# A change to a kernel

A Trainium2 kernel in Tile. Each change is traced through the code before it is run; then its result is given, and at the end why.

## The inputs

The reference program's inputs, by name, type and shape:

~~~text
x: float32 [32, 512, 256]
adj: float32 [512, 512]
L0_gnn_W1: float32 [512, 256]
L0_gnn_b1: float32 [256]
L0_gnn_W2: float32 [256, 1]
L0_gnn_b2: float32 [1]
L0_gnn_Wa: float32 [256, 256]
L0_gnn_ba: float32 [256]
L0_gnn_Wm: float32 [256, 256]
L0_gnn_bm: float32 [256]
L0_gnn_beta1: float32 []
L0_gnn_beta2: float32 []
L0_gnn_beta3: float32 []
L1_gnn_W: float32 [256, 256]
L1_gnn_b: float32 [256]
L2_gnn_W1: float32 [256, 256]
L2_gnn_W2: float32 [256]
L2_gnn_b2: float32 [1]
L2_gnn_bias2: float32 [256]
L3_gnn_W1: float32 [512, 256]
L3_gnn_b1: float32 [256]
L3_gnn_W2: float32 [256, 1]
L3_gnn_b2: float32 [1]
L3_gnn_Wa: float32 [256, 256]
L3_gnn_ba: float32 [256]
L3_gnn_Wm: float32 [256, 256]
L3_gnn_bm: float32 [256]
L3_gnn_beta1: float32 []
L3_gnn_beta2: float32 []
L3_gnn_beta3: float32 []
~~~

## The kernel

This version passes the check below. Lines that stand in the diff are not repeated here, as marked.

~~~python
from contextlib import ExitStack
import concourse.bass as bass
import concourse.tile as tile
from concourse import mybir
# ... lines 5 to 10 stand in the diff
PSUM = bass.MemoryType.PSUM
P = 128
N = 512
D = 256
# ... lines 15 to 127 stand in the diff
            ks = slice(kc * P, (kc + 1) * P)
            pu = psum()
            mm(nc, pu, [(w["W1"][:, c, ks], hT[:, c, :]) for c in range(DC)])
            nc.scalar.activation(puT[:, kc, :], pu, AF.Identity, bias=w["b1"][:, kc, :])
            pv = psum()
            mm(nc, pv, [(w["W1"][:, DC + c, ks], hT[:, c, :]) for c in range(DC)])
            nc.vector.tensor_copy(pvT[:, kc, :], pv)
# ... lines 135 to 146 stand in the diff
                    for j in range(P // G):
                        u = uc * P + j * G + t
                        scalar = puT[:, kc, u : u + 1]
                        if turn % 3 == 2:
                            nc.scalar.activation(hid[:, j, :], pvT[:, kc, :], AF.Relu, bias=scalar)
                        else:
                            nc.vector.tensor_scalar(hid[:, j, :], pvT[:, kc, :], scalar, 0.0, ALU.add, ALU.max)
                        turn += 1
                    for j in range(P // G):
                        nc.tensor.matmul(
                            s[j * G : (j + 1) * G, :],
                            w["slide"][:, kc, G - 1 - t : 2 * G - 1 - t],
                            hid[:, j, :],
                            start=(t == 0 and kc == 0),
# ... lines 161 to 167 stand in the diff
            mm(nc, pa, [(h[:, r, c * P : (c + 1) * P], SA[:, r, :]) for r in range(NC)])
            nc.vector.tensor_copy(aT[:, c, :], pa)
        for vc in range(NC):
            vs = slice(vc * P, (vc + 1) * P)
            pz = psum(D)
            mm(
                nc,
# ... lines 175 to 262 stand in the diff
    + [f"L0_gnn_{n}" for n in _GNN]
    + ["L1_gnn_W", "L1_gnn_b", "L2_gnn_W1", "L2_gnn_W2", "L2_gnn_b2", "L2_gnn_bias2"]
    + [f"L3_gnn_{n}" for n in _GNN]
)
_OUT = ((32, 512, 256), "float32")
def kernel(**inputs):
    import numpy as _np
    import concourse.bacc as _bacc
    import concourse.tile as _tile
    from concourse import mybir as _mybir
    from concourse.bass_utils import run_bass_kernel_spmd as _run
    nc = _bacc.Bacc("TRN2", target_bir_lowering=False, num_devices=1)
    arrays, args = {}, {}
    for name in _INS:
        v = _np.ascontiguousarray(_np.atleast_1d(inputs[name]))
        arrays[f"in_{name}_dram"] = v
        args[name] = nc.dram_tensor(f"in_{name}_dram", v.shape, _mybir.dt.from_np(v.dtype), kind="ExternalInput").ap()
    shape, dtype = _OUT
    out = nc.dram_tensor("out_0_dram", shape, _mybir.dt.from_np(_np.dtype(dtype)), kind="ExternalOutput").ap()
    with _tile.TileContext(nc) as tc:
        adj_seq_kernel(tc, args, out)
    r = _run(nc, [arrays], core_ids=[0])
    return r.results[0]["out_0_dram"]
~~~

## The check

Each version is built for the chip and then run in the instruction-level simulator with its race detector on. The run must end, and the outputs must be finite and agree with the reference within bounds. A version can fail by a data race, a semaphore race, a deadlock, NaN or inf, wrong values, a read of memory that it has not written, or a refusal by the build. The simulator fills memory that was never written with NaN and refuses most reads of bytes that still belong to an earlier tile. Tile gives a tile its slot at its first write; tiles of one tag take their slots in the order in which the code first writes them, while other ready work may be reordered; a deadlock over slots is found when the kernel is built. The race detector takes semaphore waits and drains, with what follows from them, as order. Queue order serves between TensorE's matmuls and transposes, except in the row-tile case below; on another engine it does not order a compute instruction's write after an earlier compute instruction's read, whatever the distance. It also counts as data races, when nothing orders them, two engines on one PSUM bank and 32-partition quadrant, reads included; two matmuls from different row tiles of one tiling mode into one bank and quadrant; and two Pool instructions in which different Q7 cores both read or both write the same 16 partitions, the cores being counted from each operand's start partition. A wait on an engine's compute instruction covers its earlier compute instructions. Most reads of SBUF or PSUM bytes last written under another tensor's name are refused, padding included.

## Change 1, to the kernel above

~~~diff
--- before.py
+++ after.py
@@ -5,6 +5,7 @@
 from concourse.masks import make_identity
 from concourse._compat import with_exitstack
 F32 = mybir.dt.float32
+I32 = mybir.dt.int32
 AF = mybir.ActivationFunctionType
 ALU = mybir.AluOpType
 AX = mybir.AxisListType
@@ -15,113 +16,491 @@
 NC = N // P
 DC = D // P
 G = 32
-PER_ITER = 2
+PER_ITER = 8
+H = P // 2
+def full(uc, vc):
+    return 3 if uc == vc else 2
+def blocks(uc):
+    found, chunks, at = [], [], 0
+    for a in range(0, NC, 2):
+        na, nb = full(uc, a), full(uc, a + 1)
+        found.append((a, at, na * P + H))
+        found.append((a + 1, at + na * P + H, nb * P + H))
+        chunks += [(a, None)] * na + [(a, a + 1)] + [(a + 1, None)] * nb
+        at += (na + nb + 1) * P
+    return found, chunks
+EC = len(blocks(0)[1])
+W = EC * P
 def mm(nc, out, pairs):
     for n, (lhsT, rhs) in enumerate(pairs):
         nc.tensor.matmul(out, lhsT, rhs, start=(n == 0), stop=(n == len(pairs) - 1))
+class Model:
+    def __init__(self, ctx, tc, a):
+        nc = self.nc = tc.nc
+        self.tc, self.a = tc, a
+        const = self.const = ctx.enter_context(tc.tile_pool(name="const", bufs=1))
+        self.ident = const.tile([P, P], F32, name="ident")
+        make_identity(nc, self.ident)
+        self.ones_row = const.tile([1, P], F32, name="ones_row")
+        nc.vector.memset(self.ones_row, 1.0)
+        self.adj = const.tile([P, NC, N], F32, name="adj")
+        for c in range(NC):
+            nc.sync.dma_start(self.adj[:, c, :], a["adj"][c * P : (c + 1) * P, :])
+        with tc.tile_pool(name="temp", bufs=1) as self.temp:
+            self.g0 = self.gnn_weights("L0_gnn")
+            self.g3 = self.gnn_weights("L3_gnn")
+        self.others()
+    def bcast(self, name, n, pool=None):
+        t = (pool or self.const).tile([P, n], F32, name=f"bc_{name}")
+        self.nc.gpsimd.dma_start(t, self.a[name].partition_broadcast(P))
+        return t
+    def load(self, name, shape, view, pool=None):
+        t = (pool or self.const).tile(shape, F32, name=f"w_{name}")
+        self.nc.scalar.dma_start(t, view)
+        return t
+    def column(self, name):
+        t = self.const.tile([P, DC, 1], F32, name=f"col_{name}")
+        self.nc.gpsimd.dma_start(t, self.a[name].rearrange("(c p o) -> p c o", p=P, o=1))
+        return t
+    def gnn_weights(self, L):
+        nc, a, const = self.nc, self.a, self.const
+        w = {"L": L}
+        w["W1"] = self.load(f"{L}_W1", [P, 2 * DC, D], a[f"{L}_W1"].rearrange("(c p) k -> p c k", p=P))
+        w["b1bc"] = self.bcast(f"{L}_b1", D)
+        w["W2bc"] = const.tile([P, D], F32, name=f"{L}_W2bc")
+        nc.gpsimd.dma_start(w["W2bc"], a[f"{L}_W2"].rearrange("k o -> (k o)").partition_broadcast(P))
+        w["b2"] = self.bcast(f"{L}_b2", 1)
+        w["nb2"] = const.tile([P, 1], F32, name=f"{L}_nb2")
+        nc.vector.tensor_scalar(w["nb2"], w["b2"], -1.0, None, ALU.mult)
+        beta = {n: self.bcast(f"{L}_beta{n}", 1) for n in (1, 2, 3)}
+        w["beta1"] = beta[1]
+        w["bcol"] = const.tile([P, DC, 1], F32, name=f"{L}_bcol")
+        w["bbc"] = const.tile([P, D], F32, name=f"{L}_bbc")
+        for key, n, bias in (("Wa", 2, "ba"), ("Wm", 3, "bm")):
+            t = self.load(f"{L}_{key}", [P, DC, D], a[f"{L}_{key}"].rearrange("(c p) e -> p c e", p=P))
+            nc.vector.tensor_scalar(t, t, beta[n], None, ALU.mult)
+            w[key] = t
+            col, bc = self.column(f"{L}_{bias}"), self.bcast(f"{L}_{bias}", D, self.temp)
+            if n == 2:
+                nc.vector.tensor_scalar(w["bcol"], col, beta[n], None, ALU.mult)
+                nc.vector.tensor_scalar(w["bbc"], bc, beta[n], None, ALU.mult)
+            else:
+                nc.vector.scalar_tensor_tensor(w["bcol"], col, beta[n], w["bcol"], ALU.mult, ALU.add)
+                nc.vector.scalar_tensor_tensor(w["bbc"], bc, beta[n], w["bbc"], ALU.mult, ALU.add)
+        return w
+    def others(self):
+        nc, a, const = self.nc, self.a, self.const
+        self.b_1 = self.column("L1_gnn_b")
+        w2 = self.column("L2_gnn_W2")
+        b2 = self.bcast("L2_gnn_b2", 1)
+        self.bias2 = self.column("L2_gnn_bias2")
+        self.twob2 = const.tile([P, 1], F32, name="twob2")
+        nc.vector.tensor_scalar(self.twob2, b2, 2.0, None, ALU.mult)
+        self.WT_1 = const.tile([P, DC, D], F32, name="WT_1")
+        self.WT_2 = const.tile([P, DC, D + 1], F32, name="WT_2")
+        self.q_bc = const.tile([P, DC, P], F32, name="q_bc")
+        self.adjT_dram = self.tc.dram_tile([P, NC, N], F32, name="adjT_dram")
+        with self.tc.tile_pool(name="prep", bufs=2, space=PSUM) as prep, self.tc.tile_pool(name="raw", bufs=1) as raw:
+            adjT = raw.tile([P, NC, N], F32, name="adjT")
+            W1_1 = self.load("L1_gnn_W", [P, DC, D], a["L1_gnn_W"].rearrange("(c p) d -> p c d", p=P), raw)
+            W1_2 = self.load("L2_gnn_W1", [P, DC, D], a["L2_gnn_W1"].rearrange("(c p) i -> p c i", p=P), raw)
+            for c in range(NC):
+                pt = prep.tile([P, N], F32, name="pt")
+                for r in range(NC):
+                    nc.tensor.transpose(pt[:, r * P : (r + 1) * P], self.adj[:, r, c * P : (c + 1) * P], self.ident)
+                nc.vector.tensor_copy(adjT[:, c, :], pt)
+            nc.sync.dma_start(self.adjT_dram, adjT)
+            for src, dst in ((W1_1, self.WT_1), (W1_2, self.WT_2)):
+                for c in range(DC):
+                    pt = prep.tile([P, N], F32, name="pt")
+                    for r in range(DC):
+                        nc.tensor.transpose(pt[:, r * P : (r + 1) * P], src[:, r, c * P : (c + 1) * P], self.ident)
+                    nc.vector.tensor_copy(dst[:, c, 0:D], pt[:, 0:D])
+            for c in range(DC):
+                pq = prep.tile([P, 1], F32, name="pq")
+                mm(nc, pq, [(W1_2[:, r, c * P : (c + 1) * P], w2[:, r, :]) for r in range(DC)])
+                nc.vector.tensor_copy(self.WT_2[:, c, D : D + 1], pq)
+                nc.vector.tensor_copy(self.q_bc[:, c, :], self.WT_2[:, c, D : D + 1].to_broadcast([P, P]))
+class Counts:
+    def __init__(self, m):
+        nc, tc, const = m.nc, m.tc, m.const
+        self.count = const.tile([P, NC, NC], F32, name="count")
+        self.before = const.tile([P, P], F32, name="before")
+        self.excess = const.tile([1, 1], I32, name="excess")
+        nc.gpsimd.memset(self.before, 1.0)
+        nc.gpsimd.affine_select(self.before, self.before, [[1, P]], ALU.is_gt, 0.0, 0, -1)
+        with tc.tile_pool(name="c_sb", bufs=2) as sb, tc.tile_pool(name="c_ps", bufs=1, space=PSUM) as ps:
+            ones_col = sb.tile([P, 1], F32, name="ones_col")
+            nc.vector.memset(ones_col, 1.0)
+            caps = sb.tile([1, NC, NC], F32, name="caps")
+            for uc in range(NC):
+                for vc, _, width in blocks(uc)[0]:
+                    nc.gpsimd.memset(caps[:, uc, vc : vc + 1], float(width))
+            for c in range(NC):
+                mask = sb.tile([P, N], F32, name="mask")
+                nc.vector.tensor_scalar(mask, m.adj[:, c, :], 0.0, None, ALU.not_equal)
+                nc.vector.tensor_reduce(self.count[:, c, :], mask.rearrange("p (c v) -> p c v", c=NC), AX.X, ALU.add)
+            flat = "p a b -> p (a b)"
+            pc = ps.tile([1, NC * NC], F32, name="pc")
+            nc.tensor.matmul(pc, ones_col, self.count.rearrange(flat), start=True, stop=True)
+            over = sb.tile([1, NC * NC], F32, name="over")
+            nc.vector.tensor_tensor(over, pc, caps.rearrange(flat), ALU.subtract)
+            most = sb.tile([1, 1], F32, name="most")
+            nc.vector.tensor_reduce(most, over, AX.X, ALU.max)
+            nc.vector.tensor_copy(self.excess, most)
+class Edges:
+    def __init__(self, ctx, m, counts):
+        nc, tc = m.nc, m.tc
+        const = ctx.enter_context(tc.tile_pool(name="edges", bufs=1))
+        self.GU = const.tile([P, NC, W], F32, name="GU")
+        self.GV = const.tile([P, NC, W], F32, name="GV")
+        self.GUT = const.tile([P, NC, EC, P], F32, name="GUT")
+        self.GVA = const.tile([P, NC, EC, P], F32, name="GVA")
+        before, count = counts.before, counts.count
+        with ExitStack() as sub:
+            one = sub.enter_context(tc.tile_pool(name="e_one", bufs=1))
+            tmp = sub.enter_context(tc.tile_pool(name="e_tmp", bufs=2))
+            ps = sub.enter_context(tc.tile_pool(name="e_ps", bufs=8, space=PSUM))
+            def psum():
+                return ps.tile([P, N], F32, name="e_pst", tag="e_pst")
+            col = one.tile([P, W + 1], F32, name="col")
+            nc.gpsimd.iota(col, [[1, W + 1]], 0, 0, allow_small_or_imprecise_dtypes=True)
+            row = one.tile([P, EC], F32, name="row")
+            nc.gpsimd.iota(row, [[P, EC]], 1, 1, allow_small_or_imprecise_dtypes=True)
+            base = one.tile([1, NC, N], F32, name="base")
+            offset = one.tile([P, NC, NC], F32, name="offset")
+            for uc in range(NC):
+                for vc, at, width in blocks(uc)[0]:
+                    nc.gpsimd.memset(offset[:, uc, vc : vc + 1], float(at))
+                    nc.gpsimd.memset(base[:, uc, vc * P : (vc + 1) * P], float(at + 1))
+            maskT = one.tile([P, NC, N], F32, name="maskT")
+            nc.sync.dma_start(maskT, m.adjT_dram)
+            for c in range(NC):
+                nc.vector.tensor_scalar(maskT[:, c, :], maskT[:, c, :], 0.0, None, ALU.not_equal)
+            first = one.tile([P, NC, NC], F32, name="first")
+            end = one.tile([P, NC, NC], F32, name="end")
+            flat = "p a b -> p (a b)"
+            pf = psum()
+            nc.tensor.matmul(pf[:, 0 : NC * NC], before, count.rearrange(flat), start=True, stop=True)
+            nc.vector.tensor_tensor(first.rearrange(flat), pf[:, 0 : NC * NC], offset.rearrange(flat), ALU.add)
+            nc.vector.tensor_tensor(end, first, count, ALU.add)
+            for uc in range(NC):
+                found, chunks = blocks(uc)
+                slot = tmp.tile([P, N], F32, name="slot")
+                pp = psum()
+                for vc in range(NC):
+                    vs = slice(vc * P, (vc + 1) * P)
+                    pairs = [
+                        (before, count[:, uc, vc : vc + 1].to_broadcast([P, P])),
+                        (m.ones_row, base[:, uc, vs]),
+                        (maskT[:, vc, uc * P : (uc + 1) * P], before),
+                    ]
+                    mm(nc, pp[:, vs], pairs)
+                nc.vector.scalar_tensor_tensor(slot, m.adj[:, uc, :], 0.0, pp, ALU.not_equal, ALU.mult)
+                for vc, at, width in found:
+                    cols = slice(at, at + width)
+                    t = tmp.tile([P, 4 * P], F32, name="from_first")
+                    nc.vector.tensor_scalar(t[:, 0:width], col[:, cols], first[:, uc, vc : vc + 1], None, ALU.is_ge)
+                    nc.vector.scalar_tensor_tensor(
+                        self.GU[:, uc, cols], col[:, cols], end[:, uc, vc : vc + 1], t[:, 0:width], ALU.is_lt, ALU.mult
+                    )
+                    pv = psum()
+                    nc.tensor.matmul(
+                        pv[:, 0:width], slot[:, vc * P : (vc + 1) * P], self.GU[:, uc, cols], start=True, stop=True
+                    )
+                    nc.vector.tensor_tensor(
+                        self.GV[:, uc, cols], pv[:, 0:width], col[:, at + 1 : at + width + 1], ALU.is_equal
+                    )
+                for c0 in range(0, EC, NC):
+                    n = min(NC, EC - c0)
+                    pt, pe, pa = psum(), psum(), psum()
+                    for k in range(n):
+                        c, ks = c0 + k, slice(k * P, (k + 1) * P)
+                        gu = self.GU[:, uc, c * P : (c + 1) * P]
+                        nc.tensor.transpose(pt[:, ks], gu, m.ident)
+                        va, vb = chunks[c]
+                        for out, src in ((pe, slot), (pa, m.adj[:, uc, :])):
+                            if vb is None:
+                                nc.tensor.matmul(out[:, ks], gu, src[:, va * P : (va + 1) * P], start=True, stop=True)
+                            else:
+                                for h, v in ((0, va), (1, vb)):
+                                    nc.tensor.matmul(
+                                        out[h * H : (h + 1) * H, ks],
+                                        gu[:, h * H : (h + 1) * H],
+                                        src[:, v * P : (v + 1) * P],
+                                        start=True,
+                                        stop=True,
+                                    )
+                    nc.scalar.copy(self.GUT[:, uc, c0 : c0 + n, :], pt[:, 0 : n * P].rearrange("p (c u) -> p c u", c=n))
+                    is_at = tmp.tile([P, NC, P], F32, name="is_at")
+                    nc.vector.tensor_tensor(
+                        is_at[:, 0:n, :],
+                        pe[:, 0 : n * P].rearrange("p (c v) -> p c v", c=n),
+                        row[:, c0 : c0 + n].unsqueeze(2).to_broadcast([P, n, P]),
+                        ALU.is_equal,
+                    )
+                    nc.vector.tensor_tensor(
+                        self.GVA[:, uc, c0 : c0 + n, :],
+                        pa[:, 0 : n * P].rearrange("p (c v) -> p c v", c=n),
+                        is_at[:, 0:n, :],
+                        ALU.mult,
+                    )
+class Gnn:
+    def __init__(self, m, e, w, act, small, gat, ps):
+        self.m, self.e, self.w = m, e, w
+        self.act, self.small, self.gat, self.ps = act, small, gat, ps
+    def psum(self):
+        return self.ps.tile([P, N], F32, name="pst", tag="pst")
+    def start(self, h, hT):
+        nc, m, w = self.m.nc, self.m, self.w
+        self.puv = self.act.tile([P, NC, 2 * D], F32, name="puv")
+        self.hWa = self.act.tile([P, NC, D], F32, name="hWa")
+        self.mhT = self.act.tile([P, DC, N], F32, name="mhT")
+        for c in range(NC):
+            cs = slice(c * P, (c + 1) * P)
+            pp = self.psum()
+            mm(nc, pp, [(hT[:, d, cs], w["W1"][:, d :: DC, :]) for d in range(DC)])
+            nc.vector.tensor_tensor(self.puv[:, c, 0:D], pp[:, 0:D], w["b1bc"], ALU.add)
+            nc.scalar.copy(self.puv[:, c, D:], pp[:, D:])
+        for c in range(0, NC, 2):
+            pp = self.psum()
+            for k in range(2):
+                cs = slice((c + k) * P, (c + k + 1) * P)
+                mm(nc, pp[:, k * D : (k + 1) * D], [(hT[:, d, cs], w["Wa"][:, d, :]) for d in range(DC)])
+            nc.scalar.copy(self.hWa[:, c : c + 2, :], pp.rearrange("p (c d) -> p c d", c=2))
+        for c in range(DC):
+            pm = self.psum()
+            mm(nc, pm, [(h[:, r, c * P : (c + 1) * P], m.adj[:, r, :]) for r in range(NC)])
+            nc.vector.tensor_tensor(self.mhT[:, c, :], pm, hT[:, c, :], ALU.mult)
+    def gather(self, uc, s, S):
+        nc, e, w, puv = self.m.nc, self.e, self.w, self.puv
+        _, chunks = blocks(uc)
+        for c0 in range(0, EC, 2):
+            n = min(2, EC - c0)
+            pg = self.gat.tile([P, 2, D], F32, name="pg")
+            for k in range(n):
+                c = c0 + k
+                gu, gv = (g[:, uc, c * P : (c + 1) * P] for g in (e.GU, e.GV))
+                va, vb = chunks[c]
+                ends = [(slice(0, P), va)] if vb is None else [(slice(0, H), va), (slice(H, P), vb)]
+                for r, v in ends:
+                    nc.tensor.matmul(pg[r, k, :], gv[:, r], puv[:, v, D:], start=True, stop=False, skip_group_check=True)
+                nc.tensor.matmul(pg[:, k, :], gu, puv[:, uc, 0:D], start=False, stop=True, skip_group_check=True)
+            for k in range(n):
+                junk = self.small.tile([P, D], F32, name="junk")
+                at = s[:, uc, c0 + k : c0 + k + 1]
+                nc.vector.scalar_tensor_tensor(junk, pg[:, k, :], 0.0, w["W2bc"], ALU.max, ALU.mult, accum_out=at)
+        nc.scalar.activation(S[:, uc, :], s[:, uc, :], AF.Exp, bias=w["nb2"], scale=-1.0)
+        nc.vector.tensor_scalar(S[:, uc, :], S[:, uc, :], 1.0, None, ALU.add)
+        nc.vector.reciprocal(S[:, uc, :], S[:, uc, :])
+    def scatter(self, uc, S, SA):
+        nc, e = self.m.nc, self.e
+        _, chunks = blocks(uc)
+        ge = self.small.tile([P, EC, P], F32, name="ge")
+        nc.gpsimd.tensor_tensor(ge, e.GVA[:, uc, :, :], S[:, uc, :].unsqueeze(2).to_broadcast([P, EC, P]), ALU.mult)
+        pa = self.psum()
+        for vc in range(NC):
+            parts = [(c, slice(0, P)) for c, vs in enumerate(chunks) if vs == (vc, None)]
+            parts += [(c, slice(0, H)) for c, vs in enumerate(chunks) if vs[1] and vs[0] == vc]
+            parts += [(c, slice(H, P)) for c, vs in enumerate(chunks) if vs[1] == vc]
+            mm(nc, pa[:, vc * P : (vc + 1) * P], [(e.GUT[r, uc, c, :], ge[r, c, :]) for c, r in parts])
+        sa = self.act.tile([P, N], F32, name="SA", bufs=6)
+        nc.scalar.copy(sa, pa)
+        SA.append(sa)
+    def edges(self):
+        s = self.small.tile([P, NC, EC], F32, name="s")
+        S = self.small.tile([P, NC, EC], F32, name="S")
+        SA = []
+        for uc in range(NC):
+            self.gather(uc, s, S)
+            if uc:
+                self.scatter(uc - 1, S, SA)
+        self.scatter(NC - 1, S, SA)
+        return SA
+def pools(ctx, tc, names):
+    return [ctx.enter_context(tc.tile_pool(name=n, bufs=b, space=s)) if s else ctx.enter_context(tc.tile_pool(name=n, bufs=b)) for n, b, s in names]
+def by_node(t):
+    return t.rearrange("p (c d) -> p c d", c=NC)
 @with_exitstack
-def adj_seq_kernel(ctx: ExitStack, tc: tile.TileContext, a: dict, out: bass.AP):
-    nc = tc.nc
-    x = a["x"]
-    B = x.shape[0]
-    const = ctx.enter_context(tc.tile_pool(name="const", bufs=1))
-    ident = const.tile([P, P], F32, name="ident")
-    make_identity(nc, ident)
-    ones_row = const.tile([1, P], F32, name="ones_row")
-    nc.vector.memset(ones_row, 1.0)
-    adj = const.tile([P, NC, N], F32, name="adj")
-    for c in range(NC):
-        nc.sync.dma_start(adj[:, c, :], a["adj"][c * P : (c + 1) * P, :])
-    adjT = const.tile([P, NC, N], F32, name="adjT")
-    def bcast(name, n):
-        t = const.tile([P, n], F32, name=f"bc_{name}")
-        nc.gpsimd.dma_start(t, a[name].partition_broadcast(P))
-        return t
-    def load(name, shape, view):
-        t = const.tile(shape, F32, name=f"w_{name}")
-        nc.scalar.dma_start(t, view)
-        return t
-    def row(name):
-        t = const.tile([1, D], F32, name=f"row_{name}")
-        nc.gpsimd.dma_start(t, a[name].partition_broadcast(1))
-        return t
-    def prepare_gnn(L):
-        w = {}
-        w["W1"] = load(f"{L}_W1", [P, 2 * DC, D], a[f"{L}_W1"].rearrange("(c p) k -> p c k", p=P))
-        b1 = const.tile([P, DC, 1], F32, name=f"{L}_b1c")
-        nc.gpsimd.dma_start(b1, a[f"{L}_b1"].rearrange("(c p o) -> p c o", p=P, o=1))
-        w["b1"] = b1
-        slide = const.tile([P, DC, 2 * G - 1], F32, name=f"{L}_slide")
+def layer0(ctx, m, e, xr, zs, B):
+    nc, tc, w = m.nc, m.tc, m.g0
+    act, small, gat, ps = pools(ctx, tc, [("act0", 2, None), ("small0", 2, None), ("gat0", 3, PSUM), ("ps0", 5, PSUM)])
+    def one(i):
+        g = Gnn(m, e, w, act, small, gat, ps)
+        h = act.tile([P, NC, D], F32, name="h")
+        nc.sync.dma_start(h, xr[i].rearrange("b p c d -> p (b c) d"))
+        hT = act.tile([P, DC, N], F32, name="hT")
+        for c in range(DC):
+            pt = g.psum()
+            for r in range(NC):
+                nc.tensor.transpose(pt[:, r * P : (r + 1) * P], h[:, r, c * P : (c + 1) * P], m.ident)
+            nc.scalar.copy(hT[:, c, :], pt)
+        g.start(h, hT)
+        SA = g.edges()
+        for c in range(DC):
+            cs = slice(c * P, (c + 1) * P)
+            pz = g.psum()
+            pairs = [(w["Wm"][:, d, cs], g.mhT[:, d, :]) for d in range(DC)]
+            mm(nc, pz, pairs + [(g.hWa[:, r, cs], SA[r]) for r in range(NC)])
+            nc.scalar.activation(hT[:, c, :], hT[:, c, :], AF.Identity, bias=w["bcol"][:, c, :], scale=w["beta1"])
+            nc.vector.tensor_tensor(hT[:, c, :], hT[:, c, :], pz, ALU.add)
+        nc.sync.dma_start(zs[i].rearrange("b p c n -> p (b c) n"), hT)
+    with tc.For_i(0, B, PER_ITER) as i:
+        for k in range(PER_ITER):
+            one(bass.ds(i + k, 1))
+@with_exitstack
+def layers12(ctx, m, zs, x2s, x2Ts, B):
+    nc, tc = m.nc, m.tc
+    act, small, ps = pools(ctx, tc, [("act1", 2, None), ("small1", 2, None), ("ps1", 8, PSUM)])
+    adjT = ctx.enter_context(tc.tile_pool(name="adjT1", bufs=1)).tile([P, NC, N], F32, name="adjT")
+    nc.sync.dma_start(adjT, m.adjT_dram)
+    def psum():
+        return ps.tile([P, N], F32, name="pst", tag="pst")
+    def one(i):
+        zT = act.tile([P, DC, N], F32, name="zT")
+        nc.sync.dma_start(zT, zs[i].rearrange("b p c n -> p (b c) n"))
+        zW = act.tile([P, NC, D], F32, name="zW")
+        for c in range(0, NC, 2):
+            pw = psum()
+            for k in range(2):
+                cs = slice((c + k) * P, (c + k + 1) * P)
+                mm(nc, pw[:, k * D : (k + 1) * D], [(zT[:, d, cs], m.WT_1[:, d, :]) for d in range(DC)])
+            nc.scalar.copy(zW[:, c : c + 2, :], pw.rearrange("p (c d) -> p c d", c=2))
+        yT = act.tile([P, DC, N], F32, name="yT")
+        for c in range(DC):
+            py = psum()
+            mm(nc, py, [(zW[:, r, c * P : (c + 1) * P], adjT[:, r, :]) for r in range(NC)])
+            nc.scalar.activation(yT[:, c, :], py, AF.Relu, bias=m.b_1[:, c, :])
+            nc.vector.tensor_tensor(yT[:, c, :], yT[:, c, :], zT[:, c, :], ALU.add)
+        f1 = small.tile([P, N], F32, name="f1")
+        pf = psum()
+        mm(nc, pf, [(m.q_bc[:, c, :], yT[:, c, :]) for c in range(DC)])
+        nc.scalar.copy(f1, pf)
+        feats = act.tile([P, NC, D], F32, name="feats")
+        fcol = small.tile([P, NC, 1], F32, name="fcol")
+        for c in range(NC):
+            pn = psum()
+            mm(nc, pn[:, 0 : D + 1], [(yT[:, r, c * P : (c + 1) * P], m.WT_2[:, r, :]) for r in range(DC)])
+            nc.scalar.copy(feats[:, c, :], pn[:, 0:D])
+            nc.vector.tensor_scalar(fcol[:, c, :], pn[:, D : D + 1], m.twob2, None, ALU.add)
+        eT = act.tile([P, NC, N], F32, name="eT")
+        for ic in range(NC):
+            t = small.tile([P, N], F32, name="logit")
+            nc.vector.tensor_scalar(t, f1, fcol[:, ic, :], None, ALU.add)
+            nc.vector.scalar_tensor_tensor(t, t, 0.01, t, ALU.mult, ALU.max)
+            mx = small.tile([P, 1], F32, name="mx")
+            nc.vector.tensor_tensor_reduce(t, t, m.adj[:, ic, :], 1.0, -3.0e38, ALU.add, ALU.max, mx)
+            nmx = small.tile([P, 1], F32, name="nmx")
+            nc.vector.tensor_scalar(nmx, mx, -1.0, None, ALU.mult)
+            total = small.tile([P, 1], F32, name="total")
+            ex = small.tile([P, N], F32, name="ex")
+            nc.scalar.activation(ex, t, AF.Exp, bias=nmx, accum_out=total)
+            rs = small.tile([P, 1], F32, name="rs")
+            nc.vector.reciprocal(rs, total)
+            scale = small.tile([P, P], F32, name="scale")
+            nc.vector.tensor_scalar(scale, m.ident, rs, None, ALU.mult)
+            pt = psum()
+            for jc in range(NC):
+                js = slice(jc * P, (jc + 1) * P)
+                nc.tensor.matmul(pt[:, js], ex[:, js], scale, start=True, stop=True)
+            nc.scalar.copy(eT[:, :, ic * P : (ic + 1) * P], pt.rearrange("p (j i) -> p j i", j=NC))
+        x2 = act.tile([P, NC, D], F32, name="x2")
+        for c in range(DC):
+            cs = slice(c * P, (c + 1) * P)
+            pv = psum()
+            mm(nc, pv, [(feats[:, jc, cs], eT[:, jc, :]) for jc in range(NC)])
+            nc.vector.scalar_tensor_tensor(yT[:, c, :], pv, m.bias2[:, c, :], yT[:, c, :], ALU.add, ALU.add)
+        for c in range(0, NC, 2):
+            pt = psum()
+            for k in range(2):
+                for d in range(DC):
+                    at = k * D + d * P
+                    nc.tensor.transpose(pt[:, at : at + P], yT[:, d, (c + k) * P : (c + k + 1) * P], m.ident)
+            nc.scalar.copy(x2[:, c : c + 2, :], pt.rearrange("p (c d) -> p c d", c=2))
+        nc.sync.dma_start(x2Ts[i].rearrange("b p c n -> p (b c) n"), yT)
+        nc.sync.dma_start(x2s[i].rearrange("b p c d -> p (b c) d"), x2)
+    with tc.For_i(0, B, PER_ITER) as i:
+        for k in range(PER_ITER):
+            one(bass.ds(i + k, 1))
+@with_exitstack
+def layer3(ctx, m, e, x2s, x2Ts, outr, B):
+    nc, tc, w = m.nc, m.tc, m.g3
+    act, small, gat, ps = pools(ctx, tc, [("act3", 2, None), ("small3", 2, None), ("gat3", 3, PSUM), ("ps3", 5, PSUM)])
+    def one(i):
+        g = Gnn(m, e, w, act, small, gat, ps)
+        h = act.tile([P, NC, D], F32, name="h")
+        nc.sync.dma_start(h, x2s[i].rearrange("b p c d -> p (b c) d"))
+        hT = act.tile([P, DC, N], F32, name="hT")
+        nc.scalar.dma_start(hT, x2Ts[i].rearrange("b p c n -> p (b c) n"))
+        g.start(h, hT)
+        for c in range(NC):
+            nc.vector.scalar_tensor_tensor(h[:, c, :], h[:, c, :], w["beta1"], w["bbc"], ALU.mult, ALU.add)
+        SA = g.edges()
+        o = act.tile([P, NC, D], F32, name="o")
+        for c in range(0, NC, 2):
+            pz = g.psum()
+            for k in range(2):
+                cs = slice((c + k) * P, (c + k + 1) * P)
+                pairs = [(g.mhT[:, d, cs], w["Wm"][:, d, :]) for d in range(DC)]
+                mm(nc, pz[:, k * D : (k + 1) * D], pairs + [(SA[r][:, cs], g.hWa[:, r, :]) for r in range(NC)])
+            nc.vector.tensor_tensor(o[:, c : c + 2, :], pz.rearrange("p (c d) -> p c d", c=2), h[:, c : c + 2, :], ALU.add)
+        nc.sync.dma_start(outr[i].rearrange("b p c d -> p (b c) d"), o)
+    with tc.For_i(0, B, PER_ITER) as i:
+        for k in range(PER_ITER):
+            one(bass.ds(i + k, 1))
+@with_exitstack
+def sparse_path(ctx, m, counts, xr, outr, B):
+    e = Edges(ctx, m, counts)
+    dram = ctx.enter_context(m.tc.tile_pool(name="dram", bufs=1, space=bass.MemoryType.DRAM))
+    zs = dram.tile([B, P, DC, N], F32, name="zs")
+    x2s = dram.tile([B, P, NC, D], F32, name="x2s")
+    x2Ts = dram.tile([B, P, DC, N], F32, name="x2Ts")
+    layer0(m, e, xr, zs, B)
+    layers12(m, zs, x2s, x2Ts, B)
+    layer3(m, e, x2s, x2Ts, outr, B)
+@with_exitstack
+def dense_path(ctx, m, xr, outr, B):
+    nc, tc, a = m.nc, m.tc, m.a
+    keep = ctx.enter_context(tc.tile_pool(name="keep", bufs=1))
+    act = ctx.enter_context(tc.tile_pool(name="dact", bufs=1))
+    hidp = ctx.enter_context(tc.tile_pool(name="hid", bufs=4))
+    small = ctx.enter_context(tc.tile_pool(name="dsmall", bufs=2))
+    ps_s = ctx.enter_context(tc.tile_pool(name="ps_s", bufs=2, space=PSUM))
+    ps = ctx.enter_context(tc.tile_pool(name="dps", bufs=5, space=PSUM))
+    def psum(n=N):
+        t = ps.tile([P, N], F32, name="dpst", tag="dpst")
+        return t[:, 0:n]
+    adjT = keep.tile([P, NC, N], F32, name="adjT")
+    nc.sync.dma_start(adjT, m.adjT_dram)
+    weights = []
+    for w in (m.g0, m.g3):
+        w = dict(w)
+        L = w["L"]
+        slide = keep.tile([P, DC, 2 * G - 1], F32, name=f"{L}_slide")
         nc.vector.memset(slide, 0.0)
-        w2 = const.tile([P, DC, 1], F32, name=f"{L}_w2")
+        w2 = keep.tile([P, DC, 1], F32, name=f"{L}_w2")
         nc.gpsimd.dma_start(w2, a[f"{L}_W2"].rearrange("(c p) o -> p c o", p=P))
         nc.vector.tensor_copy(slide[:, :, G - 1 : G], w2)
         w["slide"] = slide
-        w["b2"] = bcast(f"{L}_b2", 1)
-        beta = {n: bcast(f"{L}_beta{n}", 1) for n in (1, 2, 3)}
-        w["beta1"] = beta[1]
-        brow = const.tile([1, D], F32, name=f"{L}_brow")
-        for key, n, bias in (("Wa", 2, "ba"), ("Wm", 3, "bm")):
-            t = load(f"{L}_{key}", [P, DC, D], a[f"{L}_{key}"].rearrange("(c p) e -> p c e", p=P))
-            nc.vector.tensor_scalar(t, t, beta[n], None, ALU.mult)
-            w[key] = t
-            r = row(f"{L}_{bias}")
-            if n == 2:
-                nc.vector.tensor_scalar(brow, r, beta[n][0:1, :], None, ALU.mult)
-            else:
-                nc.vector.scalar_tensor_tensor(brow, r, beta[n][0:1, :], brow, ALU.mult, ALU.add)
-        w["brow"] = brow
-        return w
-    g0 = prepare_gnn("L0_gnn")
-    g3 = prepare_gnn("L3_gnn")
-    W1_1 = load("L1_gnn_W", [P, DC, D], a["L1_gnn_W"].rearrange("(c p) d -> p c d", p=P))
-    b_1 = row("L1_gnn_b")
-    W1_2 = load("L2_gnn_W1", [P, DC, D], a["L2_gnn_W1"].rearrange("(c p) i -> p c i", p=P))
-    w2_2 = const.tile([P, DC, 1], F32, name="w2_2")
-    nc.gpsimd.dma_start(w2_2, a["L2_gnn_W2"].rearrange("(c p o) -> p c o", p=P, o=1))
-    b2_2 = bcast("L2_gnn_b2", 1)
-    bias2 = bcast("L2_gnn_bias2", D)
-    twob2 = const.tile([P, 1], F32, name="twob2")
-    nc.vector.tensor_scalar(twob2, b2_2, 2.0, None, ALU.mult)
-    WT_1 = const.tile([P, DC, D], F32, name="WT_1")
-    WT_2 = const.tile([P, DC, D + 1], F32, name="WT_2")
-    q_bc = const.tile([P, DC, P], F32, name="q_bc")
-    with tc.tile_pool(name="prep", bufs=2, space=PSUM) as prep:
-        for c in range(NC):
-            pt = prep.tile([P, N], F32, name="pt")
-            for r in range(NC):
-                nc.tensor.transpose(pt[:, r * P : (r + 1) * P], adj[:, r, c * P : (c + 1) * P], ident)
-            nc.vector.tensor_copy(adjT[:, c, :], pt)
-        for src, dst in ((W1_1, WT_1), (W1_2, WT_2)):
-            for c in range(DC):
-                pt = prep.tile([P, N], F32, name="pt")
-                for r in range(DC):
-                    nc.tensor.transpose(pt[:, r * P : (r + 1) * P], src[:, r, c * P : (c + 1) * P], ident)
-                nc.vector.tensor_copy(dst[:, c, 0:D], pt[:, 0:D])
-        for c in range(DC):
-            pq = prep.tile([P, 1], F32, name="pq")
-            mm(nc, pq, [(W1_2[:, r, c * P : (c + 1) * P], w2_2[:, r, :]) for r in range(DC)])
-            nc.vector.tensor_copy(WT_2[:, c, D : D + 1], pq)
-            nc.vector.tensor_copy(q_bc[:, c, :], WT_2[:, c, D : D + 1].to_broadcast([P, P]))
-    act = ctx.enter_context(tc.tile_pool(name="act", bufs=2))
-    one = ctx.enter_context(tc.tile_pool(name="one", bufs=1))
-    hidp = ctx.enter_context(tc.tile_pool(name="hid", bufs=4))
-    small = ctx.enter_context(tc.tile_pool(name="small", bufs=4))
-    ps_s = ctx.enter_context(tc.tile_pool(name="ps_s", bufs=2, space=PSUM))
-    ps = ctx.enter_context(tc.tile_pool(name="ps", bufs=5, space=PSUM))
-    def psum(n=N):
-        t = ps.tile([P, N], F32, name="pst", tag="pst")
-        return t[:, 0:n]
+        b1 = keep.tile([P, DC, 1], F32, name=f"{L}_b1c")
+        nc.gpsimd.dma_start(b1, a[f"{L}_b1"].rearrange("(c p o) -> p c o", p=P, o=1))
+        w["b1"] = b1
+        weights.append(w)
+    g0, g3 = weights
+    b_1 = keep.tile([1, D], F32, name="row_b_1")
+    nc.gpsimd.dma_start(b_1, a["L1_gnn_b"].partition_broadcast(1))
+    bias2 = keep.tile([P, D], F32, name="bc_bias2")
+    nc.gpsimd.dma_start(bias2, a["L2_gnn_bias2"].partition_broadcast(P))
     def transposed(src, name):
-        t = one.tile([P, DC, N], F32, name=name, tag="srcT", bufs=2)
+        t = act.tile([P, DC, N], F32, name=name, tag="srcT", bufs=2)
         for c in range(DC):
             pt = psum()
             for r in range(NC):
-                nc.tensor.transpose(pt[:, r * P : (r + 1) * P], src[:, r, c * P : (c + 1) * P], ident)
+                nc.tensor.transpose(pt[:, r * P : (r + 1) * P], src[:, r, c * P : (c + 1) * P], m.ident)
             nc.vector.tensor_copy(t[:, c, :], pt)
         return t
     def gnn(h, w, dest):
-        hT = transposed(h, "hT")
+        hT = transposed(h, "dhT")
         puT = act.tile([P, DC, N], F32, name="puT")
         pvT = act.tile([P, DC, N], F32, name="pvT")
         for kc in range(DC):
@@ -135,12 +514,12 @@
         mT = act.tile([P, DC, N], F32, name="mT")
         for c in range(DC):
             pm = psum()
-            mm(nc, pm, [(h[:, r, c * P : (c + 1) * P], adj[:, r, :]) for r in range(NC)])
+            mm(nc, pm, [(h[:, r, c * P : (c + 1) * P], m.adj[:, r, :]) for r in range(NC)])
             nc.vector.tensor_tensor(mT[:, c, :], pm, hT[:, c, :], ALU.mult)
-        SA = act.tile([P, NC, N], F32, name="SA")
+        SA = act.tile([P, NC, N], F32, name="dSA")
         turn = 0
         for uc in range(NC):
-            s = ps_s.tile([P, N], F32, name="s")
+            s = ps_s.tile([P, N], F32, name="ds")
             for t in range(G):
                 for kc in range(DC):
                     hid = hidp.tile([P, P // G, N], F32, name="hid")
@@ -161,7 +540,7 @@
                             stop=(t == G - 1 and kc == DC - 1),
                         )
             nc.scalar.activation(SA[:, uc, :], s, AF.Sigmoid, bias=w["b2"])
-            nc.vector.tensor_tensor(SA[:, uc, :], SA[:, uc, :], adj[:, uc, :], ALU.mult)
+            nc.vector.tensor_tensor(SA[:, uc, :], SA[:, uc, :], m.adj[:, uc, :], ALU.mult)
         aT = act.tile([P, DC, N], F32, name="aT")
         for c in range(DC):
             pa = psum()
@@ -175,88 +554,89 @@
                 pz,
                 [(aT[:, c, vs], w["Wa"][:, c, :]) for c in range(DC)]
                 + [(mT[:, c, vs], w["Wm"][:, c, :]) for c in range(DC)]
-                + [(ones_row, w["brow"])],
+                + [(m.ones_row, w["bbc"][0:1, :])],
             )
             nc.vector.scalar_tensor_tensor(dest(vc), h[:, vc, :], w["beta1"], pz, ALU.mult, ALU.add)
     def layer1(z):
-        msgT = one.tile([P, DC, N], F32, name="msgT")
+        msgT = act.tile([P, DC, N], F32, name="msgT")
         for c in range(DC):
             pm = psum()
             mm(nc, pm, [(z[:, r, c * P : (c + 1) * P], adjT[:, r, :]) for r in range(NC)])
             nc.scalar.copy(msgT[:, c, :], pm)
-        y = one.tile([P, NC, D], F32, name="y")
+        y = act.tile([P, NC, D], F32, name="y")
         for ic in range(NC):
             pr = psum(D)
             mm(
                 nc,
                 pr,
-                [(msgT[:, c, ic * P : (ic + 1) * P], WT_1[:, c, :]) for c in range(DC)] + [(ones_row, b_1)],
+                [(msgT[:, c, ic * P : (ic + 1) * P], m.WT_1[:, c, :]) for c in range(DC)] + [(m.ones_row, b_1)],
             )
             nc.vector.scalar_tensor_tensor(y[:, ic, :], pr, 0.0, z[:, ic, :], ALU.max, ALU.add)
         return y
     def layer2(y):
-        yT = transposed(y, "yT")
-        f1 = one.tile([P, N], F32, name="f1")
+        yT = transposed(y, "dyT")
+        f1 = act.tile([P, N], F32, name="df1")
         pf = psum()
-        mm(nc, pf, [(q_bc[:, c, :], yT[:, c, :]) for c in range(DC)])
+        mm(nc, pf, [(m.q_bc[:, c, :], yT[:, c, :]) for c in range(DC)])
         nc.scalar.copy(f1, pf)
-        feats = one.tile([P, NC, D + 1], F32, name="feats")
-        fcol = one.tile([P, NC, 1], F32, name="fcol")
-        yb = one.tile([P, NC, D], F32, name="yb")
+        feats = act.tile([P, NC, D + 1], F32, name="dfeats")
+        fcol = act.tile([P, NC, 1], F32, name="dfcol")
+        yb = act.tile([P, NC, D], F32, name="dyb")
         nc.gpsimd.memset(feats[:, :, D : D + 1], 1.0)
         for c in range(NC):
             pn = psum(D + 1)
-            mm(nc, pn, [(yT[:, r, c * P : (c + 1) * P], WT_2[:, r, :]) for r in range(DC)])
+            mm(nc, pn, [(yT[:, r, c * P : (c + 1) * P], m.WT_2[:, r, :]) for r in range(DC)])
             nc.scalar.copy(feats[:, c, 0:D], pn[:, 0:D])
-            nc.vector.tensor_scalar(fcol[:, c, :], pn[:, D : D + 1], twob2, None, ALU.add)
+            nc.vector.tensor_scalar(fcol[:, c, :], pn[:, D : D + 1], m.twob2, None, ALU.add)
             nc.gpsimd.tensor_tensor(yb[:, c, :], y[:, c, :], bias2, ALU.add)
-        o = act.tile([P, NC, D], F32, name="x2")
+        o = act.tile([P, NC, D], F32, name="dx2")
         for ic in range(NC):
-            t = small.tile([P, N], F32, name="logit", bufs=2)
+            t = small.tile([P, N], F32, name="dlogit")
             nc.vector.tensor_scalar(t, f1, fcol[:, ic, :], None, ALU.add)
-            l = small.tile([P, N], F32, name="leaky", bufs=2)
+            l = small.tile([P, N], F32, name="dleaky")
             nc.vector.scalar_tensor_tensor(l, t, 0.01, t, ALU.mult, ALU.max)
-            nc.vector.tensor_tensor(l, l, adj[:, ic, :], ALU.add)
-            mx = small.tile([P, 1], F32, name="mx")
+            nc.vector.tensor_tensor(l, l, m.adj[:, ic, :], ALU.add)
+            mx = small.tile([P, 1], F32, name="dmx")
             nc.vector.tensor_reduce(mx, l, AX.X, ALU.max)
-            nmx = small.tile([P, 1], F32, name="nmx")
+            nmx = small.tile([P, 1], F32, name="dnmx")
             nc.vector.tensor_scalar(nmx, mx, -1.0, None, ALU.mult)
-            e = small.tile([P, N], F32, name="e", bufs=2)
-            nc.scalar.activation(e, l, AF.Exp, bias=nmx)
+            ex = small.tile([P, N], F32, name="dex")
+            nc.scalar.activation(ex, l, AF.Exp, bias=nmx)
             pt = psum()
             for jc in range(NC):
                 js = slice(jc * P, (jc + 1) * P)
-                nc.tensor.transpose(pt[:, js], e[:, js], ident)
-            eT = small.tile([P, N], F32, name="eT", bufs=2)
+                nc.tensor.transpose(pt[:, js], ex[:, js], m.ident)
+            eT = small.tile([P, N], F32, name="deT")
             nc.scalar.copy(eT, pt)
             pv = psum(D + 1)
             mm(nc, pv, [(eT[:, jc * P : (jc + 1) * P], feats[:, jc, :]) for jc in range(NC)])
-            rs = small.tile([P, 1], F32, name="rs")
+            rs = small.tile([P, 1], F32, name="drs")
             nc.vector.reciprocal(rs, pv[:, D : D + 1])
             nc.vector.scalar_tensor_tensor(o[:, ic, :], pv[:, 0:D], rs, yb[:, ic, :], ALU.mult, ALU.add)
         return o
-    xr = x.rearrange("b (c p) d -> b c p d", p=P)
-    outr = out.rearrange("b (c p) d -> b c p d", p=P)
-    with tc.For_i(0, B, PER_ITER) as i:
-        hs = []
-        for k in range(PER_ITER):
-            h = act.tile([P, NC, D], F32, name="h")
-            for c in range(NC):
-                src = xr[bass.ds(i + k, 1), c].rearrange("b p d -> p (b d)")
-                (nc.sync if c % 2 == 0 else nc.scalar).dma_start(h[:, c, :], src)
-            hs.append(h)
-        zs = []
-        for h in hs:
-            z = act.tile([P, NC, D], F32, name="z")
-            gnn(h, g0, lambda vc, z=z: z[:, vc, :])
-            zs.append(z)
-        x2s = [layer2(layer1(z)) for z in zs]
-        for k, x2 in enumerate(x2s):
-            o = act.tile([P, NC, D], F32, name="o")
-            gnn(x2, g3, lambda vc, o=o: o[:, vc, :])
-            for c in range(NC):
-                dst = outr[bass.ds(i + k, 1), c].rearrange("b p d -> p (b d)")
-                nc.sync.dma_start(dst, o[:, c, :])
+    with tc.For_i(0, B, 1) as i:
+        h = act.tile([P, NC, D], F32, name="dh")
+        nc.sync.dma_start(h, xr[bass.ds(i, 1)].rearrange("b p c d -> p (b c) d"))
+        z = act.tile([P, NC, D], F32, name="dz")
+        gnn(h, g0, lambda vc: z[:, vc, :])
+        x2 = layer2(layer1(z))
+        o = act.tile([P, NC, D], F32, name="do")
+        gnn(x2, g3, lambda vc: o[:, vc, :])
+        nc.sync.dma_start(outr[bass.ds(i, 1)].rearrange("b p c d -> p (b c) d"), o)
+@with_exitstack
+def adj_seq_kernel(ctx: ExitStack, tc: tile.TileContext, a: dict, out: bass.AP):
+    nc = tc.nc
+    x = a["x"]
+    B = x.shape[0]
+    xr = x.rearrange("b (c p) d -> b p c d", p=P)
+    outr = out.rearrange("b (c p) d -> b p c d", p=P)
+    m = Model(ctx, tc, a)
+    counts = Counts(m)
+    excess = nc.values_load(counts.excess[0:1, 0:1])
+    with tc.If(excess > 0) as branch:
+        dense_path(m, xr, outr, B)
+    with branch.Else():
+        sparse_path(m, counts, xr, outr, B)
 _GNN = ["W1", "b1", "W2", "b2", "Wa", "ba", "Wm", "bm", "beta1", "beta2", "beta3"]
 _INS = (
     ["x", "adj"]
~~~

### Trace

1. Diff in order.
 - Header: adds `I32`, `PER_ITER = 8`, `H = 64`, and `blocks`, `EC` and `W` for a sparse edge layout.
 - `Model`: const pool, weights, a `temp` pool, a `raw` pool, PSUM `prep`, and the DRAM tile `adjT_dram`.
 - `Counts`: edge counts, `caps`, and `excess` as int32.
 - `Edges`: GU, GV, GUT, GVA and PSUM tag `e_pst` with 8 slots.
 - `Gnn`: `start`, `gather` (tag `pg`), `scatter` (`ge`, `pa`, `SA` with bufs=6).
 - `layer0`, `layers12`, `layer3`: DRAM scratch `zs`, `x2s`, `x2Ts`.
 - `dense_path`: the old kernel under new names, bufs=1, `For_i(0, B, 1)`.
 - The entry takes `tc.If(excess > 0)`, dense or sparse.

2. Block sizes. uc=0: a=0 gives na=3, nb=2, so 6 chunks; a=2 gives 2, 2, so 5. EC=11, W=1408. uc=3: 5, then 2+3+1=6, again 11. For uc=0, `found` is (0,0,448), (1,448,320), (2,768,320), (3,1088,320), ending at 1408. Every GU and GV column is therefore written. `from_first` holds 512 columns, at least 448.

3. Edge values. `before[p,j]` is 1 for j>p, so `pf` is the exclusive prefix of counts. `first` adds `at`. `pp` is the row prefix, plus `at + 1` from `base`, plus the edges earlier in the row from `maskT`. So `slot` is the edge's column plus 1. GU marks columns in [first, end). `pv` gives slot[u(e), v], compared with `col[:, at + 1 : ...]`, which is column plus 1. An empty column yields 0 against at least 1, so GV is 0 there. `row` is 128c+1+p, the same number down the partitions. Consistent.

4. Last group in `Edges`: c0=8, n=3. Are `pe[:, 0:384]` and `pa` fully written? A mixed chunk writes partitions 0-63 and 64-127; a full chunk writes all. Yes. These halves are column tiles with K=128. Each `start=True` clears bits only in its own quadrants, so neither half disturbs the other.

5. `gather`: `pg` is 2 x 256 fp32, one bank. With k=0 the halves start in quadrants 0-1 and 2-3, then `gu` with start=False adds over all 128 partitions, where bits are set. With k=1 the start clears the bank's bits. Does that lose k=0? Its accumulation is finished and only bits are cleared, as the Trainium skill's PSUM page states. At c0=10, n=1 and only k=0 is read. All 11 columns of `s` are filled by `accum_out`. Empty edges give s=0, so S is finite.

6. `scatter`: half chunks use `e.GUT[r, uc, c, :]` with r of 64 rows, at row 0 for even vc and at row 64 for odd vc, all into the one bank of `pa`. Is this two row tiles of one mode in one bank and quadrant? For uc=0 the order is: vc=0, three full chunks then the row-0 half; vc=1, two full chunks then the row-64 half; vc=2, two full then the row-0 half; vc=3, two full then the row-64 half. `parts` lists full chunks first, and `full` returns at least 2. So every pair of differing row tiles has K=128 matmuls between, in the same bank. A full-height matmul is not a different row tile of the 64-row mode, and queue order holds on both its sides, so the pair is ordered through it. No group contains both halves. The suspicion closes on the list order in `parts`.

7. Mathematics of the sample. `SA[u,v]` = sum over e of GUT[e,u]·S·GVA[e,v]. `layer0` adds hWa^T SA and Wm^T mhT, with `bcol` = beta2·ba + beta3·bm: the old formula reassociated. `layer3` does it untransposed with `bbc`. The sigmoid is 1/(1+exp(-s-b2)), `nb2` being -b2. In `layers12`, zW then adjT equals the old product, and multiplying by `ident*rs` both transposes and normalises. `bias2` is added by column. These match.

8. PSUM banks: `e_ps` 8; `gat`+`ps` 3+5=8; `ps1` 8; dense 2+5=7. `prep` and `c_ps` are closed before these open.

9. SBUF bytes in `layer3`, small tiles padded to 32.
 - Const: ident, ones_row and adj 9216. Each GNN set is 11264+8·32=11520, two 23040. Others: 2048+2080+1024+160=5312. Counts: 64+512+32=608. Sum 38176.
 - Edges: 4·22528=90112.
 - act3: 2·(8192+5·4096)=57344, plus SA 6·2048=12288, giving 69632.
 - small3: 2·(1024+5632+192+192)=14080.
 - Total 212000. Usable is about 208 KiB, about 212,800, so about 800 bytes remain. It fits, narrowly. `layers12` needs 57344+13632+8192=79168 beside the edges, less than the 83712 of `layer3`. Dense has no edge tiles.

10. Slots. SA: a sample takes 4 of 6. The next sample takes 2, then waits for the previous sample's readers, all of which precede it in code. `pg` and `pst` tiles are each evacuated by an engine that needs no later slot. In dense, `srcT` has 2 slots, and z, x2 and h have separate tags. The second `puT` waits for the first gnn's readers only. No cycle.

11. Operands. `ge` on gpsimd reads GVA and S, both SBUF. Vector ops have at most one PSUM tensor input (`over`, `slot`, `is_at`, `o`). All Vector inputs start at partition 0. `excess` is copied as int32 before `values_load`. `w["W1"][:, d :: DC, :]` is [P,2,256] against an output of [P,512]: equal element counts, 512, one bank. Whether the builder wants equal ranks is not shown. `dram_tile`, `tensor_tensor_reduce` and the If's register handling also rest on the builder.

12. DRAM scratch: `zs`, `x2s` and `x2Ts` are Tile tiles, written for all 32 samples in one loop and read in the next; the loop's back-edge barrier and Tile's tracking order them. `adjT_dram` is written from the whole `adjT` before `maskT` reads it. If `excess` were positive, dense would compute the same result.

13. Weighing: no certain fault was found. The riskiest access is the 64-row half matmul in `scatter`, closed by `parts` placing full chunks between halves. Next come the about 800 bytes of SBUF margin and the builder calls of step 11. A pass is forecast.

Verdict before the run: it passes the check (chance of passing: 73 in 100).

### Result

The version failed with a data race.

~~~text
PsumBankConflict: PSUM bank conflict (core 0): PE WRITE(pst_5997) and the earlier PE WRITE(pst_5997) both use PSUM bank 3, partitions 0-31, and nothing orders them: the earlier instruction is PE instruction #326 and engine PE is only synchronized with PE instructions through #311. PSUM collision: two Tensor Engine matmuls from different row tiles (stationary operands at SBUF partitions 0 and 64, tiling mode 64x128) write the same PSUM bank quadrant (partitions 0-127 and 0-127) without ordering. The PE array runs different row tiles of one tiling mode concurrently; on trn2 this is NRT error 1004 (PSUM_COLLISION) at 4 or more fp32 columns per matmul and silently wrong sums at 1-2 columns.
Prior Instruction I-6001 :  PE Matmult out=[dt.float32@pst_5997_set:[[512, 128], [1, 128]]] in=[dt.float32@ge_5995_set+384:[[1408, 64], [1, 128]], dt.float32@GUT_5340_set+384:[[5632, 64], [1, 128]]] start_tensor_calc=False stop_tensor_calc=True tile_size=(64, 128) tile_position=(0, 0) 
Current Instruction I-6004 :  PE Matmult out=[dt.float32@pst_5997_set+128:[[512, 128], [1, 128]]] in=[dt.float32@ge_5995_set+90496:[[1408, 64], [1, 128]], dt.float32@GUT_5340_set+360832:[[5632, 64], [1, 128]]] start_tensor_calc=False stop_tensor_calc=True tile_size=(64, 128) tile_position=(64, 0) 
~~~

## Trying a fix

The message names two PE writes of `pst_5997`, the `pa` of `scatter`. I-6001 reads rows from 0 at `ge` offset 384, which is chunk 3, and writes column 0. I-6004 reads offset 90496 = 64·1408 + 384, the upper half of chunk 3, and writes column 128. These are the last matmuls of vc=0 and vc=1 at uc=0. Step 6 saw this pair but took the two full-height matmuls between them as order. They are not: queue order does not serve across these two row tiles, and PE is synchronized only through #311, before #326. The change's single `pa = self.psum()` set it off. A repair can keep the two row tiles in separate banks or put a wait or an explicit drain between them. Lower halves occur only at even vc and upper halves only at odd vc, so one tile per parity suffices, without an added sum. Halves in `gather` and `Edges` are column tiles.

~~~diff
--- before.py
+++ after.py
@@ -299,12 +299,13 @@
         ge = self.small.tile([P, EC, P], F32, name="ge")
         nc.gpsimd.tensor_tensor(ge, e.GVA[:, uc, :, :], S[:, uc, :].unsqueeze(2).to_broadcast([P, EC, P]), ALU.mult)
-        pa = self.psum()
+        pa = [self.psum(), self.psum()]
         for vc in range(NC):
             parts = [(c, slice(0, P)) for c, vs in enumerate(chunks) if vs == (vc, None)]
             parts += [(c, slice(0, H)) for c, vs in enumerate(chunks) if vs[1] and vs[0] == vc]
             parts += [(c, slice(H, P)) for c, vs in enumerate(chunks) if vs[1] == vc]
-            mm(nc, pa[:, vc * P : (vc + 1) * P], [(e.GUT[r, uc, c, :], ge[r, c, :]) for c, r in parts])
+            mm(nc, pa[vc % 2][:, vc * P : (vc + 1) * P], [(e.GUT[r, uc, c, :], ge[r, c, :]) for c, r in parts])
         sa = self.act.tile([P, N], F32, name="SA", bufs=6)
-        nc.scalar.copy(sa, pa)
+        for k in range(2):
+            nc.scalar.copy(by_node(sa)[:, k::2, :], by_node(pa[k])[:, k::2, :])
         SA.append(sa)
     def edges(self):
~~~

Each bank now receives 64-row matmuls from one row tile only, and a reused slot waits for the copy that drained it, which waited for its matmuls. The copies read exactly the written columns. PSUM stays at 3+5 banks and SBUF is unchanged, but a scatter now takes two of the five `pst` slots. Both are emptied by copies needing only an `sa` slot, so no cycle is seen. A later fault hidden by this race remains possible. Chance of passing: 85 in 100.

The patched version passed the check.

The run met no race, deadlock or wrong value. The race in the failing run came from the sparse branch, so a pass on the same inputs says nothing of how `dense_path` would run. The patched version was not run on a chip. The patch cures the reported fault: each `pa` tile receives 64-row matmuls from one row tile. The physical bank may still serve the other row tile later, when its `pst` slot is reused, so the try's sentence on banks holds only for one tile's life; the wait for the copy that drained the slot then orders the two. The patch costs a second `pst` slot of the five and one more copy per `scatter`, and keeps the whole change. The printed code shows no other place to mend.

## Why change 1 failed

The rule is in the stated check: queue order serves between TensorE's matmuls and transposes except across row tiles of one tiling mode in one bank and quadrant, and only semaphore waits and drains, with what follows from them, count there. Two full-height matmuls (chunks 4 and 5) are neither, although they stand between the two halves in the queue. Disjoint columns do not help, since the conflict goes by bank and quadrant.

The Trainium skill's PSUM page gives the same hazard: two TensorE writes from different row tiles of one tiling mode into one bank and quadrant raise error 1004.

Before the change the printed matmuls contracted over all 128 partitions or over the single row of `ones_row` at partition 0. Their only partition slices were of outputs, as in `s[j * G : (j + 1) * G, :]`, which are column tiles. No bank could meet stationary rows from both 0 and 64.

Whether the full-height matmuls between would separate the pair on a chip was not run.

The trace in hindsight. Step 6 went wrong. It found the exact pair, then closed it with "queue order holds on both its sides, so the pair is ordered through it". That chained two queue orders through a full-height matmul. The check exempts row tiles of one tiling mode in one bank and quadrant from queue order and accepts waits and drains; no printed rule makes an intervening matmul of another mode a barrier. The counts in the step were right: vc=0 ends in a row-0 half, and vc=1 has two full matmuls before its row-64 half.

The missing question was which semaphore wait lies between them. `mm` only issues matmuls, and in the failing version the first reader of `pa`, `nc.scalar.copy(sa, pa)`, comes after all four `vc`, so none is printed. Step 13 repeated the claim by saying `parts` closes the access. The parity that step 6 listed, row 0 for even vc and row 64 for odd vc, is what the patched version uses to part the banks. The space sums of step 9 recount correctly to 212000, and the block layout of step 2 holds.

To carry over. When a change slices contraction rows so that matmuls use different row tiles of one tiling mode, list the PSUM bank and the quadrants that each writes, and require separate banks, separate quadrants, or a real wait or an explicit drain between them. Full-height matmuls issued between them do not count as order for this check.
